# A change to a kernel

A Trainium2 kernel in raw Bass for eight cores. Each change is traced through the code before it is run; then its result is given, and at the end why.

## The inputs

From the reference program:

~~~python
kernel_name = 'mk_seq_postln_d1_jaxref_2048_6a10a5'
~~~

The reference program's inputs, by name, type and shape, before any split over the cores:

~~~text
L0_attn_x: float32 [8, 2048, 2048]
L0_attn_nu_log: float32 [256]
L0_attn_theta_log: float32 [256]
L0_attn_B_re: float32 [256, 2048]
L0_attn_B_im: float32 [256, 2048]
L0_attn_C_re: float32 [2048, 256]
L0_attn_C_im: float32 [2048, 256]
L0_attn_D: float32 [2048]
L0_ffn_norm_w: float32 [2048]
L0_ffn_w_gv: float32 [16384, 2048]
L0_ffn_w_out: float32 [2048, 8192]
~~~

## The kernel

This version passes the check below. Parts that the changes do not touch are left out, as marked.

~~~python
import numpy as np
import ml_dtypes
import concourse.bass as bass
import concourse.mybir as mybir
from concourse.bass_utils import run_bass_kernel_spmd
F32 = mybir.dt.float32
BF16 = mybir.dt.bfloat16
F16 = mybir.dt.float16
F8 = mybir.dt.float8e4
I32 = mybir.dt.int32
AF = mybir.ActivationFunctionType
OP = mybir.AluOpType
AX = mybir.AxisListType
D = 2048
T = 2048
NS = 256
OH = 8192
UN = OH // 128
# ... lines 19 to 21 left out
TWO_PI = 6.283185307179586
RND = 1536.0
# ... lines 24 to 31 stand in the diff
        self.known, self.at, self.n, self.sem = known, {}, {}, {}
    def did(self, sem, *event):
        self.n[sem] = self.n.get(sem, 0) + 1
        if event:
            self.at[event] = (sem, self.n[sem])
        return self.sem[sem], 1
    def landed(self, sem, *event):
        self.n[sem] = self.n.get(sem, 0) + 16
        if event:
            self.at[event] = (sem, self.n[sem])
        return self.sem[sem], 16
    def when(self, *event):
        sem, value = ("vec", 1) if self.known is None else self.known[event]
        return self.sem[sem], value
    def own(self, sem):
        return self.sem[sem], self.n[sem]
def build_program(known=None):
    nc = bass.Bass("TRN2", target_bir_lowering=False)
    C = Count(known)
    did, landed, when, own = C.did, C.landed, C.when, C.own
    x_h = nc.dram_tensor("x", [T, D], F32, kind="ExternalInput").ap()
    B_h = nc.dram_tensor("B", [128, 16, 512], F32, kind="ExternalInput").ap()
    C_h = nc.dram_tensor("C", [128, 4, D], F32, kind="ExternalInput").ap()
    nul_h = nc.dram_tensor("nul", [128, 2], F32, kind="ExternalInput").ap()
# ... lines 56 to 63 stand in the diff
    ones_h = nc.inline_tensor(np.ones((128, 128), np.float32), "ones").ap()
# ... lines 65 to 71 stand in the diff
    arena = nc.alloc_sbuf_tensor("arena", [128, WORDS], F32)
    ps = nc.alloc_psum_tensor("ps", [128, 4096], F32)
    def f32(at, n):
        return arena[:, at:at + n]
    def f16(at, n):
        return arena[:, at:at + n // 2].bitcast(F16)
    def b16(at, n):
        return arena[:, at:at + n // 2].bitcast(BF16)
    def f8(at, n):
        return arena[:, at:at + n // 4].bitcast(F8)
    def bank(k):
# ... lines 83 to 93 stand in the diff
    wtot = col(82)
    stat = [col(108 + 24 * k, 24) for k in range(2)]
# ... lines 96 to 110 left out
    XR = [f32(at, 2048) for at in (24576, 26624, 28672, 30720)]
    cosT = [f32(32768 + nh * 1024, 512) for nh in range(2)]
    sinT = [f32(32768 + nh * 1024 + 512, 512) for nh in range(2)]
    H = b16(34816, 2048).rearrange("p (s t) -> p s t", s=4)
    t1, t2, t3, t4 = (f32(35840 + 512 * k, 512) for k in range(4))
# ... lines 116 to 122 stand in the diff
        return f16(op_at(o, u), 4096)
    BB = [b16(op_at(3, 1), 4096).rearrange("p (a n) -> p a n", a=8),
          b16(op_at(2, 1), 4096).rearrange("p (a n) -> p a n", a=8)]
    QUAD = {(0, 0): 0, (0, 1): 3, (1, 0): 1, (1, 1): 2}
    SX11, SX12, SX21, SS1, SS2 = (f16(28672 + 512 * k, 1024) for k in range(5))
    SX22 = [f16(28672 + 512 * (5 + k), 1024) for k in range(2)]
    SS4 = [f16(28672 + 512 * (7 + k), 1024) for k in range(2)]
    RAW = [f32(33280 + 1024 * k, 1024) for k in range(3)]
    SGN = [f16(36352 + 512 * k, 1024) for k in range(2)]
    dqrep = f32(37376, 2048)
    MX, MN = b16(39424, 2048), b16(40448, 2048)
# ... lines 134 to 144 stand in the diff
    Z = [f32(36864 + 2048 * k, 2048) for k in range(4)]
    TF = [f32(45056, 2048), f32(43008, 2048)]
    HR = [arena[:, 47616 + 1024 * k:47616 + 1024 * (k + 1)] for k in range(3)]
# ... lines 148 to 166 stand in the diff
        s.dma_start(out=c_id, in_=id_h[:]).then_inc(*landed("d_const"))
        s.dma_start(out=c_idh, in_=idh_h[:]).then_inc(*landed("d_const"))
        s.dma_start(out=c_idb, in_=idb_h[:]).then_inc(*landed("d_const"))
        s.dma_start(out=c_ones, in_=ones_h[:]).then_inc(*landed("d_const", "const"))
        s.dma_start(out=iota, in_=iota_h[:]).then_inc(*landed("d_iota", "iota"))
        for i in range(4):
            s.dma_start(out=XR[i], in_=x_h[i * 128:(i + 1) * 128, :]).then_inc(*landed(f"d_xa{i}", "x", 0, i))
# ... lines 174 to 230 stand in the diff
        for i in range(3, 7):
            s.wait_ge(*when("q2", i - 3))
            hrload(i)
        s.wait_ge(*when("am2t", 1))
        for i in range(4):
            s.dma_start(out=Z[i], in_=x1sp[i]).then_inc(*landed(f"d_z{i}", "z1", 0, i))
        for n in range(32):
            c, kq, du = n // 8, n % 8 // 2, n % 2
            if n % 8 == 4 and c:
                for i in range(4):
                    s.wait_ge(*when("out", c - 1, i))
                    s.dma_start(out=Z[i], in_=x1sp[c * 4 + i]).then_inc(*landed(f"d_z{i}", "z1", c, i))
# ... lines 243 to 248 stand in the diff
                    hrload(i)
        for i in range(4):
            for half in range(2):
                s.wait_ge(*when("fin" if half == 0 else "finb", 3, i))
                s.dma_start(out=out_h[(12 + i) * 128:(13 + i) * 128, half * 1024:(half + 1) * 1024],
                            in_=Z[i][:, half * 1024:(half + 1) * 1024]).then_inc(*landed("d_oh", "oh"))
# ... lines 255 to 257 left out
    def pool_program(g):
        for k in range(2):
            g.dma_start(out=BB[k], in_=B_h[:, 8 * k:8 * k + 8, :]).then_inc(*landed(f"d_b{k}", "b", k))
        g.dma_start(out=CB, in_=C_h[:]).then_inc(*landed("d_c", "c"))
        g.wait_ge(*when("rep"))
        g.tensor_scalar(DR, DR, 1.0, None, OP.add).then_inc(*did("pool", "dr"))
        for c in range(NC):
# ... lines 265 to 268 left out
            for i in range(4):
                k = c * 4 + i
                g.wait_ge(*when("x1", c, i))
                g.dma_start(out=x1sp[k], in_=XR[i]).then_inc(*landed(f"d_st{i}", "x1st", c, i))
# ... lines 273 to 277 left out
                if c + 1 < NC and i:
# ... lines 279 to 281 left out
                    g.dma_start(out=XR[i - 1], in_=x_h[r0:r0 + 128, :]).then_inc(
                        *landed(f"d_xb{i - 1}", "x", c + 1, i - 1))
            if c + 1 < NC:
                g.wait_ge(*when("x1st", c, 3))
                g.wait_ge(*own("pool"))
# ... lines 287 to 324 stand in the diff
                k = c * 4 + i
                g.dma_start(out=out_h[k * 128:(k + 1) * 128, :], in_=Z[i]).then_inc(
                    *landed(f"d_out{i}", "out", c, i))
    def act_program(a):
        abs_at = [0]
# ... lines 330 to 336 stand in the diff
            a.wait_ge(*when("xt", c, i, g))
            if c and i == 0 and g == 0:
# ... lines 339 to 342 left out
        def q_evict(c, i, kh):
# ... lines 344 to 347 left out
            a.activation(operand(QUAD[kh, h], u).rearrange("p (a t) -> p a t", a=8)[:, :, i * 128:(i + 1) * 128],
                         bank(6 + kh).bitcast(F16).rearrange("p (a t) -> p a t", a=8), AF.Copy,
                         bias=-RND).then_inc(*did("act", "qe", c, i, kh))
# ... lines 351 to 355 left out
        a.activation(pA, nul, AF.Abs).then_inc(*did("act"))
# ... lines 357 to 372 left out
            a.activation(cosT[nh] if which == 0 else sinT[nh], t3, AF.Sin, scale=-TWO_PI).then_inc(
                *did("act", "trig", k))
# ... lines 375 to 403 stand in the diff
        for c in range(NC):
            a.wait_ge(*when("rep_mm", c))
# ... lines 406 to 411 left out
        abs_sum(NABS)
        def sign(j, qd):
            if j >= UN:
                return
            n = 4 * j + qd
            dst = (SX11, SX12, SX21, SX22[j % 2])[qd]
            a.wait_ge(*when("w", n))
            if n == 0:
                a.wait_ge(*when("th"))
                a.wait_ge(*when("hn", 3, 3))
            if qd == 0 and j:
                a.wait_ge(*when("mm", j - 1, 1))
                a.wait_ge(*when("S3", j - 1))
            elif qd == 1 and j:
                a.wait_ge(*when("mm", j - 1, 2))
                a.wait_ge(*when("S4", j - 1))
            elif qd == 2 and j:
                a.wait_ge(*when("mm", j - 1, 7))
            elif qd == 3 and j >= 2:
                a.wait_ge(*when("mm", j - 2, 4))
            a.activation(dst, RAW[n % 3], AF.Sign, bias=nth).then_inc(*did("act"))
# ... lines 433 to 460 stand in the diff
            if j < UN:
                a.wait_ge(*when("mm", j, 1))
                if j >= 2:
                    a.wait_ge(*when("h2", j - 2, 0))
# ... lines 465 to 498 stand in the diff
            a.activation(HR[i % 3].bitcast(F16), TF[i % 2 if i < 4 else 0], AF.Copy, bias=RND).then_inc(*did("act", "rd", i))
        def root2(c, i):
            a.wait_ge(*when("var2", c, i))
            a.activation(sq2[i], sq2[i], AF.Sqrt).then_inc(*did("act", "root2", c, i))
        def final(c, i):
            a.wait_ge(*when("nm", c, i))
            z_ = Z[i] if c < 3 else Z[i][:, 0:1024]
            a.activation(z_, z_, AF.Identity, bias=nm2[i], scale=rc2[i]).then_inc(*did("act", "fin", c, i))
# ... lines 507 to 530 left out
    def pe_program(t):
        def x_transpose(c, i):
            t.wait_ge(*when("x", c, i))
            for g in range(4):
# ... lines 535 to 537 left out
                for k in range(4):
                    at = (4 * g + k) * 128
                    r = t.transpose(bank(4 + g % 2)[:, k * 128:(k + 1) * 128], XR[i][:, at:at + 128], c_id)
                r.then_inc(*did("pe", "xt", c, i, g))
        def q_transpose(c, i):
            t.wait_ge(*when("q", c, i))
            k0 = c * 4 + i
            for kh in range(2):
                if k0:
                    t.wait_ge(*when("qe", (k0 - 1) // 4, (k0 - 1) % 4, kh))
                for k in range(8):
                    at = (8 * kh + k) * 128
# ... lines 550 to 600 left out
        def gv(j, p):
            dst = pair({1: j % 2, 3: j % 2, 5: j % 2, 6: j % 2, 2: 2, 4: 3, 7: 3}[p])
# ... lines 603 to 607 left out
            r.then_inc(*did("pe", "mm", j, p))
# ... lines 609 to 611 left out
        for j in range(UN + 1):
# ... lines 613 to 637 left out
            if j == 22:
                t.wait_ge(*when("osum"))
                t.matmul(pair(3)[:, 0:1], c_ones, wtot, start=True, stop=True).then_inc(*did("pe", "otot"))
                t.wait_ge(*when("thw"))
# ... lines 642 to 646 left out
        t.wait_ge(*when("c11", UN - 1))
# ... lines 648 to 650 left out
        def s2mm(c):
            t.wait_ge(*when("diag2", c))
            if c == 0:
                t.wait_ge(*when("g12", UN - 2))
            t.matmul(bank(0) if c == 0 else bank(4), c_ones, DG, start=True, stop=True).then_inc(
                *did("pe", "s2mm", c))
        def om(n, p):
# ... lines 658 to 666 stand in the diff
        t.wait_ge(*when("c21", UN - 1))
        for k in range(12):
            r = t.transpose(bank(6 + k // 8).bitcast(BF16)[:, k % 8 * 128:(k % 8 + 1) * 128],
                            MX[:, 512 + k * 128:512 + (k + 1) * 128], c_idb)
        r.then_inc(*did("pe", "mxt", 1))
# ... lines 672 to 678 stand in the diff
                    t.wait_ge(*when("g12", UN - 1))
                if n >= 2:
                    t.wait_ge(*when("a12", n - 2))
                om(n, 1)
            if n:
                t.wait_ge(*when("a22a", n - 1))
                om(n - 1, 3)
                t.wait_ge(*when("a22c", n - 1))
                om(n - 1, 4)
            if n == 32:
                break
            if n == 0:
                t.wait_ge(*when("q2", 3))
                om(n, 2)
            t.wait_ge(*when("C2", m, 2))
            t.wait_ge(*when("a11a", n))
            om(n, 6)
            if n:
# ... lines 697 to 700 left out
                om(n, 2)
            t.wait_ge(*when("C2", m, 4))
            if n:
# ... lines 704 to 709 stand in the diff
    def vec_program(v):
        def after():
            v.wait_ge(*own("vec"))
        v.wait_ge(*when("p2"))
        v.tensor_scalar(pB, pB, 1.0, None, OP.add).then_inc(*did("vec", "v1"))
        v.wait_ge(*when("p3"))
        v.tensor_scalar(pA, nul, 0.0, None, OP.max).then_inc(*did("vec"))
        after()
        v.tensor_tensor(pA, pA, pB, OP.add).then_inc(*did("vec", "v3"))
        v.wait_ge(*when("p7"))
        v.tensor_scalar(gam, gam, -1.0, 1.0, OP.mult, OP.add).then_inc(*did("vec"))
        after()
        v.tensor_scalar(gam, gam, 0.0, None, OP.max).then_inc(*did("vec", "v5"))
        v.wait_ge(*when("theta"))
        v.wait_ge(*when("iota"))
        v.tensor_scalar(thl, thl, 1.0 / TWO_PI, None, OP.mult).then_inc(*did("vec"))
        after()
        for k in range(4):
            nh, which = k // 2, k % 2
            after()
            v.tensor_scalar(t1, iota, thl[:, nh:nh + 1], 0.25 if which == 0 else 0.0, OP.mult, OP.add).then_inc(
                *did("vec"))
            after()
            v.tensor_copy(t2.bitcast(I32), t1).then_inc(*did("vec"))
# ... lines 734 to 736 left out
            v.tensor_copy(t3, t2.bitcast(I32)).then_inc(*did("vec"))
            after()
            v.tensor_tensor(t1, t1, t3, OP.subtract).then_inc(*did("vec"))
            after()
            v.scalar_tensor_tensor(t3, t1, 0.5, t1, OP.is_gt, OP.subtract).then_inc(*did("vec", "frac", k))
        def rotate(c, nh):
# ... lines 743 to 751 left out
            v.scalar_tensor_tensor(t1, br, g, co, OP.mult, OP.mult).then_inc(*did("vec"))
            v.wait_ge(*when("bu", c, 2 + nh))
            v.scalar_tensor_tensor(t2, bi, g, si, OP.mult, OP.mult).then_inc(*did("vec"))
            v.scalar_tensor_tensor(t3, br, g, si, OP.mult, OP.mult).then_inc(*did("vec"))
            v.scalar_tensor_tensor(t4, bi, g, co, OP.mult, OP.mult).then_inc(*did("vec"))
            after()
            v.tensor_tensor(t1, t1, t2, OP.add).then_inc(*did("vec"))
            v.tensor_tensor(t3, t3, t4, OP.subtract).then_inc(*did("vec"))
            after()
            v.tensor_tensor_scan(t2, a_col, t1, 0.0 if c == 0 else car(nh, 0), OP.mult, OP.add).then_inc(*did("vec"))
            v.tensor_tensor_scan(t4, a_col, t3, 0.0 if c == 0 else car(nh, 1), OP.mult, OP.add).then_inc(*did("vec"))
            after()
            v.tensor_tensor(t1, t2, co, OP.mult).then_inc(*did("vec"))
            v.tensor_tensor(t3, t4, si, OP.mult).then_inc(*did("vec"))
# ... lines 766 to 768 left out
            v.tensor_tensor(H[:, nh, :], t1, t3, OP.add).then_inc(*did("vec"))
            v.tensor_tensor(car(nh, 0), t1[:, 511:512], t3[:, 511:512], OP.add).then_inc(*did("vec"))
            after()
            v.tensor_tensor(t1, t4, co, OP.mult).then_inc(*did("vec"))
            v.tensor_tensor(t3, t2, si, OP.mult).then_inc(*did("vec"))
            after()
            v.tensor_tensor(H[:, 2 + nh, :], t1, t3, OP.subtract).then_inc(*did("vec"))
            v.tensor_tensor(car(nh, 1), t1[:, 511:512], t3[:, 511:512], OP.subtract).then_inc(*did("vec", "H", c, nh))
        def norm_stats(c, i):
# ... lines 778 to 780 left out
            v.tensor_tensor(XR[i], XR[i], ps[:, 0:2048], OP.add).then_inc(*did("vec", "z", c, i))
# ... lines 782 to 787 left out
            v.tensor_scalar(sq[k][:, 0:1], mv[k][:, 1:2], EPS, None, OP.add).then_inc(*did("vec"))
            after()
            v.scalar_tensor_tensor(sq[k][:, 1:2], sq[k][:, 0:1], EPS, mv[k][:, 1:2], OP.mult, OP.add).then_inc(
                *did("vec", "var", c, i))
        def norm_apply(c, i):
# ... lines 793 to 796 left out
            v.tensor_tensor(rr[k], sq[k][:, 0:1], rc[k][:, 1:2], OP.mult).then_inc(*did("vec"))
            v.tensor_scalar(XR[i], XR[i], mv[k][:, 0:1], rc[k][:, 0:1], OP.subtract, OP.mult).then_inc(
                *did("vec", "x1", c, i))
        def quantise(c, i):
# ... lines 801 to 804 left out
            v.tensor_reduce(mabs[k], HN, AX.X, OP.max, apply_absolute_value=True).then_inc(*did("vec"))
            after()
            v.tensor_scalar(a_i, mabs[k], rr[k], 1e-5, OP.mult, OP.max).then_inc(*did("vec"))
# ... lines 808 to 810 left out
            v.tensor_scalar(sc[k], tmpc[k], rr[k], QB, OP.mult, OP.mult).then_inc(*did("vec"))
# ... lines 812 to 814 left out
            v.tensor_scalar(Q16, HN, sc[k], RND, OP.mult, OP.add).then_inc(*did("vec", "q", c, i))
# ... lines 816 to 839 left out
        for u in range(2):
            Y11, Y21, Y22, Y12 = (operand(o, u) for o in range(4))
            T1, T2, T4 = (operand(o, u) for o in range(4, 7))
            v.tensor_tensor(T1, Y12, Y11, OP.subtract).then_inc(*did("vec"))
            after()
            v.tensor_tensor(T2, Y22, T1, OP.subtract).then_inc(*did("vec"))
            v.tensor_tensor(Y12, Y22, Y12, OP.subtract).then_inc(*did("vec"))
            after()
            v.tensor_tensor(T4, Y21, T2, OP.subtract).then_inc(*did("vec", "T4"))
        v.wait_ge(*when("abs", NABS - 1))
        v.reduce_sum(wtot, slots, axis=AX.X).then_inc(*did("vec", "wsum"))
        v.wait_ge(*when("wtot"))
        v.tensor_scalar(th, bank(7)[:, 0:1], 1.0 / (D * 2.0 * OH), 1e-5, OP.mult, OP.max).then_inc(*did("vec"))
        after()
        v.tensor_scalar(nth, th, -0.5, None, OP.mult).then_inc(*did("vec"))
        after()
        v.tensor_scalar(th, th, 0.5, None, OP.mult).then_inc(*did("vec", "th"))
        after()
        def qadd(j, qd):
# ... lines 859 to 861 left out
            dst = (SX11, SX12, SX21, SX22[j % 2])[qd]
            v.wait_ge(*when("sg", n))
            v.tensor_tensor(dst, dst, SGN[n % 2], OP.add).then_inc(*did("vec", "qa", n))
        def combos(j):
            after()
            if j:
                v.wait_ge(*when("mm", j - 1, 5))
            v.tensor_tensor(SS1, SX21, SX22[j % 2], OP.add).then_inc(*did("vec", "S1", j))
            after()
            if j:
                v.wait_ge(*when("mm", j - 1, 6))
            v.tensor_tensor(SS2, SS1, SX11, OP.subtract).then_inc(*did("vec", "S2", j))
            v.tensor_tensor(SX21, SX11, SX21, OP.subtract).then_inc(*did("vec", "S3", j))
            after()
# ... lines 876 to 889 stand in the diff
            v.tensor_tensor(MN[:, lo:hi], MN[:, lo:hi], H2[:, lo:hi], OP.min).then_inc(*did("vec"))
            after()
            v.tensor_scalar(MN[:, lo:hi], MN[:, lo:hi], -1.0, None, OP.mult).then_inc(*did("vec"))
            after()
            v.tensor_tensor(MX[:, lo:hi], MX[:, lo:hi], MN[:, lo:hi], OP.max).then_inc(*did("vec", "mx2", part))
        qadd(0, 0)
        v.wait_ge(*when("dqr", 3))
        v.tensor_scalar(dqrep, dqrep, th, 1.0 / QB, OP.mult, OP.mult).then_inc(*did("vec"))
        v.tensor_scalar(dqv, am, th, 1.0 / QB, OP.mult, OP.mult).then_inc(*did("vec", "dqv"))
        qadd(0, 1)
        qadd(0, 2)
        for j in range(UN + 1):
            if j:
                v.wait_ge(*when("mm", j - 1, 7))
                v.wait_ge(*when("u", j - 1))
                v.tensor_tensor(BU, BU, pair(3), OP.add).then_inc(*did("vec", "c22", j - 1))
            if j < UN:
# ... lines 907 to 912 stand in the diff
                v.wait_ge(*when("mm", j - 1, 4))
                v.wait_ge(*when("y", j - 1))
                v.tensor_tensor(BY, BY, pair(3), OP.add).then_inc(*did("vec", "c21", j - 1))
# ... lines 916 to 919 left out
                v.tensor_tensor(H2[:, 0:1024], BY, BS1[(j - 1) % 2], OP.mult).then_inc(*did("vec", "h2", j - 1, 0))
            if j == UN:
# ... lines 922 to 927 stand in the diff
                    v.wait_ge(*when("h2st", j - 2, 1))
                v.tensor_tensor(H2[:, 1024:2048], BU, BG, OP.mult).then_inc(*did("vec", "h2", j - 1, 1))
            if j == UN:
# ... lines 931 to 935 left out
                    v.tensor_copy(MX, H2).then_inc(*did("vec"))
                    v.tensor_copy(MN, H2).then_inc(*did("vec", "mxn", j - 1))
                else:
                    v.tensor_tensor(MX, MX, H2, OP.max).then_inc(*did("vec"))
                    v.tensor_tensor(MN, MN, H2, OP.min).then_inc(*did("vec", "mxn", j - 1))
            v.wait_ge(*when("mm", j, 2))
            v.wait_ge(*when("s1", j))
            v.tensor_tensor(BS1[j % 2], BS1[j % 2], pair(2), OP.add).then_inc(*did("vec", "c11", j))
            after()
# ... lines 945 to 950 stand in the diff
                    *did("vec"))
                after()
# ... lines 953 to 960 stand in the diff
            v.wait_ge(*when("mxt", part))
            for where, k, c in tiles:
                v.tensor_reduce(s2c[:, c * 4:c * 4 + 4],
                                bank(where).bitcast(BF16).rearrange("p (k t) -> p k t", k=8)[:, k:k + 4, :],
                                AX.X, OP.max).then_inc(*did("vec", "am2t", part))
            lo, hi = (0, 4) if part == 0 else (4, 16)
            s_, d_, q_ = s2c[:, lo:hi], dq2[:, lo:hi], dqv[:, lo:hi]
            after()
            v.tensor_tensor(d_, s_, q_, OP.mult).then_inc(*did("vec"))
            after()
            v.tensor_scalar(d_, d_, 1e-5, None, OP.max).then_inc(*did("vec"))
# ... lines 972 to 974 left out
            v.tensor_tensor(s_, s_, q_, OP.mult).then_inc(*did("vec"))
            after()
            v.tensor_scalar(s_, s_, QB, None, OP.mult).then_inc(*did("vec"))
            v.tensor_scalar(d_, d_, thw, 0.5 / QB, OP.mult, OP.mult).then_inc(*did("vec"))
# ... lines 979 to 986 left out
        def scale2(i):
            m = i // 4
            v.wait_ge(*when("hr", i))
            if i == 0:
                v.wait_ge(*when("h2st", UN - 1, 0))
                v.wait_ge(*when("h2st", UN - 1, 1))
# ... lines 993 to 1004 left out
        def whole2(i):
            m, g = i // 4, i % 4
            kh, mm = g // 2, (g % 2) * 4
            v.wait_ge(*when("rd", i))
            if m >= 2:
                v.wait_ge(*when("om", 2 * (m - 2) + 1, 4))
            elif m == 0 and g == 0:
                v.wait_ge(*when("mm", UN - 1, 4))
            for h in range(2):
                src = HR[i % 3].bitcast(F16).rearrange("p (j u h t) -> p j u h t", j=4, u=2, h=2)[:, :, :, h, :]
                dst = xs(m % 2, 2 * h + kh).rearrange("p (j u t) -> p j u t", j=8, u=2)[:, mm:mm + 4, :, :]
                v.tensor_scalar(dst, src, -RND, None, OP.add).then_inc(*did("vec", "q2", i))
        def combos2(m, first):
            X11, X12, X21, X22, S1, S2, S4 = (xs(m % 2, o) for o in range(7))
            after()
            if first:
                v.tensor_tensor(S1, X21, X22, OP.add).then_inc(*did("vec", "C2", m, 1))
                after()
                v.tensor_tensor(S2, S1, X11, OP.subtract).then_inc(*did("vec", "C2", m, 2))
            else:
                v.tensor_tensor(S4, X12, S2, OP.subtract).then_inc(*did("vec", "C2", m, 3))
                v.tensor_tensor(X21, X11, X21, OP.subtract).then_inc(*did("vec", "C2", m, 4))
        def acc(n, h, dh):
            at = (n % 2) * 1024 + dh * 512
            return ACC[:, :, h, at:at + 512]
        def take(n, p, bankpair, h, dh, name, first):
            src = pair(bankpair).rearrange("p (u d) -> p u d", u=2)
            v.wait_ge(*when("om", n, p))
            after()
            if first:
                v.tensor_copy(acc(n, h, dh), src).then_inc(*did("vec", name, n))
            else:
                v.tensor_tensor(acc(n, h, dh), acc(n, h, dh), src, OP.add).then_inc(*did("vec", name, n))
        stat2 = [slots[:, 24 * i:24 * i + 24] for i in range(4)]
        def residual(c, du, i):
# ... lines 1040 to 1042 left out
            v.scalar_tensor_tensor(z_, ACC[:, i // 2, i % 2, du * 1024:(du + 1) * 1024], dq2[:, n:n + 1], z_,
                                   OP.mult, OP.add).then_inc(*did("vec", "res", c, du))
# ... lines 1045 to 1051 left out
            v.tensor_scalar(sq2[i], mv2[i][:, 1:2], EPS / 4, None, OP.add).then_inc(*did("vec", "var2", c, i))
# ... lines 1053 to 1144 left out
        def last_apply(i):
            z_ = Z[i][:, 1024:2048]
            after()
            v.tensor_scalar(z_, z_, rc2[i], nm2[i], OP.mult, OP.add).then_inc(*did("vec", "finb", 3, i))
# ... lines 1149 to 1160 left out
    for name, one in zip(SEMS, held):
        C.sem[name] = one.__enter__()
# ... lines 1163 to 1168 left out
    for one in reversed(held):
        one.__exit__(None, None, None)
    return nc, C.at
_CACHE = {}
def kernel(L0_attn_x, L0_attn_nu_log, L0_attn_theta_log, L0_attn_B_re,
           L0_attn_B_im, L0_attn_C_re, L0_attn_C_im, L0_attn_D,
           L0_ffn_norm_w, L0_ffn_w_gv, L0_ffn_w_out):
    x = np.asarray(L0_attn_x)
    BATCH = x.shape[0]
    if "nc" not in _CACHE:
# ... lines 1179 to 1187 stand in the diff
    c = np.ascontiguousarray(c.T.reshape(4, 128, D).transpose(1, 0, 2))
    nul = np.ascontiguousarray(np.asarray(L0_attn_nu_log).reshape(2, 128).T)
    thl = np.ascontiguousarray(np.asarray(L0_attn_theta_log).reshape(2, 128).T)
    Dv = np.ascontiguousarray(np.broadcast_to(np.asarray(L0_attn_D).reshape(1, D), (128, D)))
    nw = np.ascontiguousarray(np.broadcast_to(np.asarray(L0_ffn_norm_w).reshape(1, D), (128, D)))
    in_maps = []
    for bb in range(BATCH):
        in_maps.append({"x": np.ascontiguousarray(x[bb]), "B": b, "C": c, "nul": nul, "thl": thl,
                        "Dv": Dv, "nw": nw, "wg": wg, "wo": wo})
    res = run_bass_kernel_spmd(nc, in_maps, core_ids=list(range(BATCH)))
    out = np.empty((BATCH, T, D), dtype=np.float32)
# ... lines 1199 to 1201 left out
~~~

## The check

Each version is built for the chip and then run in the instruction-level simulator with its race detector on. The run must end, and the outputs must be finite and agree with the reference within bounds. A version can fail by a data race, a semaphore race, a deadlock, NaN or inf, wrong values, a read of memory that it has not written, or a refusal by the build. The simulator fills memory that was never written with NaN and refuses most reads of bytes that still belong to an earlier tile.

## Change 1, to the kernel above

~~~diff
--- before.py
+++ after.py
@@ -24,8 +24,8 @@
 OPS = {1: 0, 2: 1, 3: 2, 7: 3, 5: 4, 6: 5, 4: 6}
 SEMS = ("vec", "act", "pe", "pool", "d_const", "d_rep", "d_iota", "d_b0", "d_b1", "d_c",
         "d_xa0", "d_xa1", "d_xa2", "d_xa3", "d_xb0", "d_xb1", "d_xb2", "d_xb3",
-        "d_st0", "d_st1", "d_st2", "d_st3", "d_abs0", "d_abs1", "d_abs2", "d_w0", "d_w1", "d_w2", "d_wo",
-        "d_h20", "d_h21", "d_wc", "d_wb0", "d_wb1", "d_hr0", "d_hr1", "d_hr2", "d_z0", "d_z1", "d_z2", "d_z3",
+        "d_st0", "d_st1", "d_st2", "d_st3", "d_abs0", "d_abs1", "d_abs2", "d_abs3", "d_abs4", "d_abs5", "d_abs6", "d_w0", "d_w1", "d_w2", "d_wo0", "d_wo1",
+        "d_h20", "d_h21", "d_wc0", "d_wc1", "d_wa0", "d_wa1", "d_wb0", "d_wb1", "d_hr0", "d_hr1", "d_hr2", "d_z0", "d_z1", "d_z2", "d_z3",
         "d_oh", "d_out0", "d_out1", "d_out2", "d_out3")
 class Count:
     def __init__(self, known):
@@ -56,8 +56,8 @@
     thl_h = nc.dram_tensor("thl", [128, 2], F32, kind="ExternalInput").ap()
     Dv_h = nc.dram_tensor("Dv", [128, D], F32, kind="ExternalInput").ap()
     nw_h = nc.dram_tensor("nw", [128, D], F32, kind="ExternalInput").ap()
-    wg_h = nc.dram_tensor("wg", [UN, 128, 4096], F32, kind="ExternalInput").ap()
-    wo_h = nc.dram_tensor("wo", [32, 128, 4096], F32, kind="ExternalInput").ap()
+    wg_h = nc.dram_tensor("wg", [4 * UN, 128, 1024], F32, kind="ExternalInput").ap()
+    wo_h = nc.dram_tensor("wo", [128, 128, 1024], F32, kind="ExternalInput").ap()
     id_h = nc.inline_tensor(np.eye(128, dtype=np.float32), "ident").ap()
     idh_h = nc.inline_tensor(np.eye(128, dtype=np.float16), "identh").ap()
     idb_h = nc.inline_tensor(np.eye(128, dtype=ml_dtypes.bfloat16), "identb").ap()
@@ -65,7 +65,8 @@
     iota_h = nc.inline_tensor(np.tile(np.arange(1, 513, dtype=np.float32), (128, 1)), "iota").ap()
     x1sp = nc.dram_tensor("x1sp", [16, 128, D], F32, kind="Internal").ap()
     h2sp = nc.dram_tensor("h2sp", [NC, 128, UN, 512], BF16, kind="Internal").ap()
-    wcs = nc.dram_tensor("wcs", [4, 2, 128, 8, 3584], F8, kind="Internal").ap()
+    wca = nc.dram_tensor("wca", [4, 2, 128, 8, 2, 768], F8, kind="Internal").ap()
+    wcb = nc.dram_tensor("wcb", [4, 2, 128, 8, 2, 1024], F8, kind="Internal").ap()
     out_h = nc.dram_tensor("out", [T, D], F32, kind="ExternalOutput").ap()
     h2st = h2sp.rearrange("(u h) p j t -> h p u j t", h=2)
     WORDS = 53184
@@ -83,11 +84,11 @@
         return ps[:, k * 512:(k + 1) * 512]
     def pair(k):
         return ps[:, k * 1024:(k + 1) * 1024]
-    KB = 52480
+    KB = 52352
     c_id, c_ones, c_idh, c_idb = f32(KB, 128), f32(KB + 128, 128), f16(KB + 256, 128), b16(KB + 320, 128)
-    slots = f32(KB + 384, 128)
+    slots = f32(KB + 384, 256)
     def col(k, n=1):
-        return arena[:, KB + 512 + k:KB + 512 + k + n]
+        return arena[:, KB + 640 + k:KB + 640 + k + n]
     nul, thl, pA, pB, mag, gam = col(0, 2), col(2, 2), col(4, 2), col(6, 2), col(8, 2), col(10, 2)
     th, nth, thw, nthw = col(14), col(15), col(16), col(17)
     am, dqv, s2c, dq2 = col(18, 16), col(34, 16), col(50, 16), col(66, 16)
@@ -116,7 +117,7 @@
     DR, NW, HN = f32(37888, 2048), f32(39936, 2048), f32(41984, 2048)
     iota = HN[:, 0:512]
     Q16 = f16(44032, 2048)
-    AB = [f32(45056 + 2048 * k, 2048) for k in range(3)]
+    AB = [f32(45056 + 1024 * k, 1024) for k in range(7)]
     def op_at(o, u):
         return o * 4096 + u * 2048
     def operand(o, u):
@@ -134,11 +135,13 @@
     BS1 = [f32(41472 + 1024 * k, 1024) for k in range(2)]
     BY, BU, BG = (f32(43520 + 1024 * k, 1024) for k in range(3))
     H2 = b16(46592, 2048)
-    WRAW = f32(47616, 2048)
-    QW = f16(49664, 2048)
+    WRAW = [f32(47616 + 1024 * k, 1024) for k in range(2)]
+    QW = [f16(49664 + 512 * k, 1024) for k in range(2)]
     SGW = f16(50688, 1024)
-    CMB = f8(51200, 3584)
-    WB = [f8(7168 * k, 28672).rearrange("p (m o n) -> p m o n", m=8, o=7) for k in range(2)]
+    CMB = [f8(51200 + 448 * k, 1792) for k in range(2)]
+    WA = [f8(7168 * k, 12288).rearrange("p (m c o n) -> p m c o n", m=8, c=2, o=3) for k in range(2)]
+    WBB = [f8(7168 * k + 3072, 16384).rearrange("p (m c o n) -> p m c o n", m=8, c=2, o=4) for k in range(2)]
+    MOVA, MOVB = {1: 0, 2: 1, 6: 2}, {3: 0, 7: 1, 5: 2, 4: 3}
     def xs(b, o):
         return f16(14336 + 7168 * b + 1024 * o, 2048)
     ACC = f32(28672, 8192).rearrange("p (u h d) -> p u h d", u=2, h=2)
@@ -148,19 +151,18 @@
     S2R = [f32(50688 + 512 * k, 512) for k in range(2)]
     DG = f32(51712, 512)
     XO = {1: 0, 2: 1, 7: 2, 4: 3, 5: 4, 6: 5, 3: 6}
-    NABS = 128
-    NWA = 64
-    ITEMS = 64
-    def wpos(j, pos):
+    NABS = 4 * UN
+    NWA = 128
+    def wpos(j, place):
         if j < 22:
-            k = j * 3 + pos
-            return ("sum", k) if k < NWA else None
-        if j >= 23 and pos != 1:
-            first = [k for k in range(ITEMS) if 23 + k * 40 // ITEMS == j]
-            n = 0 if pos == 0 else 1
-            return ("item", first[n]) if n < len(first) else None
-        return None
-    WPLACES = [(j, p) for j in range(UN) for p in range(3) if wpos(j, p)]
+            k = j * 6 + place
+            return [("sum", k)] if k < NWA else []
+        if 23 <= j < 63:
+            lo, hi = (j - 23) * NWA // 40, (j - 22) * NWA // 40
+            places = (0, 2, 3, 5) if hi - lo == 4 else (0, 2, 5)
+            return [("item", lo + places.index(place))] if place in places else []
+        return []
+    WORDER = [one for j in range(UN) for place in range(6) for one in wpos(j, place)]
     def sync_program(s):
         s.dma_start(out=nul, in_=nul_h[:]).then_inc(*landed("d_const"))
         s.dma_start(out=thl, in_=thl_h[:]).then_inc(*landed("d_const"))
@@ -174,57 +176,67 @@
         s.dma_start(out=DR, in_=Dv_h[:]).then_inc(*landed("d_rep"))
         s.dma_start(out=NW, in_=nw_h[:]).then_inc(*landed("d_rep", "rep"))
         for n in range(NABS):
-            if n >= 3:
-                s.wait_ge(*when("abs", n - 3))
-            s.dma_start(out=AB[n % 3], in_=wg_h[n // 2][:, (n % 2) * 2048:(n % 2 + 1) * 2048]).then_inc(
-                *landed(f"d_abs{n % 3}", "ld", n))
+            if n >= 7:
+                s.wait_ge(*when("abs", n - 7))
+            s.dma_start(out=AB[n % 7], in_=wg_h[n]).then_inc(*landed(f"d_abs{n % 7}", "ld", n))
         def wgload(n):
             if n < 4 * UN:
-                s.dma_start(out=RAW[n % 3], in_=wg_h[n // 4][:, (n % 4) * 1024:(n % 4 + 1) * 1024]).then_inc(
+                s.dma_start(out=RAW[n % 3], in_=wg_h[n]).then_inc(
                     *landed(f"d_w{n % 3}", "w", n))
         def woload(i):
-            kind, k = wpos(*WPLACES[i])
-            s.dma_start(out=WRAW, in_=wo_h[k // 2][:, (k % 2) * 2048:(k % 2 + 1) * 2048]).then_inc(
-                *landed("d_wo", "wo", kind, k))
+            if i < len(WORDER):
+                kind, k = WORDER[i]
+                if i >= 2:
+                    s.wait_ge(*when("wused", *WORDER[i - 2]))
+                s.dma_start(out=WRAW[i % 2], in_=wo_h[k]).then_inc(
+                    *landed(f"d_wo{i % 2}", "wo", kind, k))
         s.wait_ge(*when("H", 3, 1))
         s.wait_ge(*when("mix", 3, 3))
         for n in range(3):
             wgload(n)
         s.wait_ge(*when("abs", NABS - 1))
-        s.wait_ge(*when("abs", NABS - 2))
+        for n in range(2, 8):
+            s.wait_ge(*when("abs", NABS - n))
         woload(0)
-        i = 1
+        woload(1)
+        i = 2
         for j in range(-1, UN - 1):
             for qd in range(4):
-                if j >= 0 and qd < 3 and wpos(j, qd):
-                    kind, k = wpos(j, qd)
-                    if i < len(WPLACES):
-                        s.wait_ge(*when("wused", kind, k))
+                for place in ((), (0, 1, 2), (3,), (4,))[qd]:
+                    if j >= 0 and wpos(j, place):
                         woload(i)
-                    i += 1
+                        i += 1
                 s.wait_ge(*when("sg", 4 * (j + 1) + qd))
                 wgload(4 * (j + 1) + qd + 3)
+            if j >= 0 and wpos(j, 5):
+                woload(i)
+                i += 1
+        def waload(n):
+            s.dma_start(out=WA[n % 2].rearrange("p m c o n -> p m (c o n)"),
+                        in_=wca[n % 8 // 2, n % 2].rearrange("p m c n -> p m (c n)")).then_inc(
+                *landed(f"d_wa{n % 2}", "wa", n))
         def wbload(n):
-            kq, du = n % 8 // 2, n % 2
-            for g in range(2):
-                s.dma_start(out=WB[n % 2][:, 4 * g:4 * g + 4].rearrange("p m o n -> p m (o n)"),
-                            in_=wcs[kq, du][:, 4 * g:4 * g + 4, :]).then_inc(
-                    *landed(f"d_wb{n % 2}", "wb", n))
+            s.dma_start(out=WBB[n % 2].rearrange("p m c o n -> p m (c o n)"),
+                        in_=wcb[n % 8 // 2, n % 2].rearrange("p m c n -> p m (c n)")).then_inc(
+                *landed(f"d_wb{n % 2}", "wb", n))
         def hrload(i):
             m, g = i // 4, i % 4
             c, kq = m // 4, m % 4
             j0 = (32 if g >= 2 else 0) + kq * 8 + (g % 2) * 4
             s.dma_start(out=HR[i % 3].bitcast(BF16), in_=h2sp[c][:, j0:j0 + 4, :].rearrange("p j t -> p (j t)")
                         ).then_inc(*landed(f"d_hr{i % 3}", "hr", i))
-        s.wait_ge(*when("wc", ITEMS - 1))
-        s.wait_ge(*when("cmb", ITEMS - 1))
+        s.wait_ge(*when("wc", NWA - 1))
+        s.wait_ge(*when("wc", NWA - 2))
+        s.wait_ge(*when("cmb", NWA - 1))
         s.wait_ge(*when("h2st", UN - 2, 0))
         s.wait_ge(*when("h2st", UN - 2, 1))
         for i in range(3):
             hrload(i)
         s.wait_ge(*when("mm", UN - 1, 2))
+        waload(0)
         wbload(0)
-        s.wait_ge(*when("mm", UN - 1, 4))
+        s.wait_ge(*when("mm", UN - 1, 3))
+        waload(1)
         wbload(1)
         s.wait_ge(*when("h2st", UN - 1, 0))
         s.wait_ge(*when("h2st", UN - 1, 1))
@@ -243,6 +255,9 @@
             if n >= 1 and n + 1 < 32:
                 s.wait_ge(*when("om", n - 1, 4))
                 wbload(n + 1)
+            if n + 2 < 32:
+                s.wait_ge(*when("om", n, 2))
+                waload(n + 2)
             for i in range(7 + n * 2, 9 + n * 2):
                 if i < 64:
                     s.wait_ge(*when("q2", i - 3))
@@ -287,38 +302,45 @@
                 r0 = (c + 1) * 512 + 3 * 128
                 g.dma_start(out=XR[3], in_=x_h[r0:r0 + 128, :]).then_inc(*landed("d_xb3", "x", c + 1, 3))
         def combine(k):
-            q11, q12, q21, q22 = (QW[:, 512 * i:512 * (i + 1)] for i in range(4))
-            cm = [CMB[:, 512 * i:512 * (i + 1)] for i in range(7)]
-            g.wait_ge(*when("wadd", k, 1))
-            if k:
-                g.wait_ge(*when("wc", k - 1))
-            g.tensor_copy(cm[0], q11, saturate=False).then_inc(*did("pool"))
-            g.tensor_copy(cm[1], q21, saturate=False).then_inc(*did("pool"))
-            g.tensor_copy(cm[2], q22, saturate=False).then_inc(*did("pool"))
-            g.tensor_tensor(cm[3], q22, q12, OP.subtract, saturate=False).then_inc(*did("pool"))
-            g.tensor_tensor(cm[4], q12, q11, OP.subtract, saturate=False).then_inc(*did("pool"))
+            q11, q12, q21, q22 = (QW[k % 2][:, 256 * i:256 * (i + 1)] for i in range(4))
+            y11, y21, t2_, y22, t3_, t1_, t4_ = (CMB[k % 2][:, 256 * i:256 * (i + 1)] for i in range(7))
+            g.wait_ge(*when("wadd", k))
+            if k >= 2:
+                g.wait_ge(*when("wc", k - 2))
+            g.tensor_tensor(t1_, q12, q11, OP.subtract, saturate=False).then_inc(*did("pool"))
+            g.tensor_copy(y11, q11, saturate=False).then_inc(*did("pool"))
+            g.tensor_tensor(t3_, q22, q12, OP.subtract, saturate=False).then_inc(*did("pool"))
             g.wait_ge(*own("pool"))
-            g.tensor_tensor(cm[5], q22, cm[4], OP.subtract, saturate=False).then_inc(*did("pool"))
+            g.tensor_tensor(t2_, q22, t1_, OP.subtract, saturate=False).then_inc(*did("pool"))
+            g.tensor_copy(y21, q21, saturate=False).then_inc(*did("pool"))
+            g.tensor_copy(y22, q22, saturate=False).then_inc(*did("pool"))
             g.wait_ge(*own("pool"))
-            g.tensor_tensor(cm[6], q21, cm[5], OP.subtract, saturate=False).then_inc(*did("pool", "cmb", k))
+            g.tensor_tensor(t4_, q21, t2_, OP.subtract, saturate=False).then_inc(*did("pool", "cmb", k))
             g.wait_ge(*own("pool"))
-            mm, du = k // 2, k % 2
-            g.dma_start(out=wcs[mm // 8, du][:, mm % 8, :], in_=CMB).then_inc(*landed("d_wc", "wc", k))
+            mm, du, ch = k // 4, k // 2 % 2, k % 2
+            g.dma_start(out=wca[mm // 8, du][:, mm % 8, ch, :], in_=CMB[k % 2][:, 0:768]).then_inc(
+                *landed(f"d_wc{k % 2}"))
+            g.dma_start(out=wcb[mm // 8, du][:, mm % 8, ch, :], in_=CMB[k % 2][:, 768:1792]).then_inc(
+                *landed(f"d_wc{k % 2}", "wc", k))
         def h2store(j, h):
             g.wait_ge(*when("h2", j, h))
             g.dma_start(out=h2st[h][:, :, j, :], in_=H2[:, h * 1024:(h + 1) * 1024].rearrange(
                 "p (u t) -> p u t", u=2)).then_inc(*landed(f"d_h2{h}", "h2st", j, h))
+        def combine_at(j, place):
+            for kind, k in wpos(j, place):
+                if kind == "item":
+                    combine(k)
         for j in range(UN + 1):
-            if j < UN and wpos(j, 0) and wpos(j, 0)[0] == "item" and j == 23:
-                pass
-            if j:
+            if j:
+                combine_at(j - 1, 5)
                 h2store(j - 1, 0)
-            if j < UN and wpos(j, 0) and wpos(j, 0)[0] == "item":
-                combine(wpos(j, 0)[1])
+            if j < UN:
+                combine_at(j, 0)
             if j:
                 h2store(j - 1, 1)
-            if j < UN and wpos(j, 2) and wpos(j, 2)[0] == "item":
-                combine(wpos(j, 2)[1])
+            if j < UN:
+                combine_at(j, 2)
+                combine_at(j, 3)
         for c in range(NC - 1):
             for i in range(4):
                 g.wait_ge(*when("fin", c, i))
@@ -330,7 +352,7 @@
         def abs_sum(count):
             for n in range(abs_at[0], min(abs_at[0] + count, NABS)):
                 a.wait_ge(*when("ld", n))
-                a.activation(AB[n % 3], AB[n % 3], AF.Abs, accum_out=slots[:, n:n + 1]).then_inc(
+                a.activation(AB[n % 7], AB[n % 7], AF.Abs, accum_out=slots[:, n:n + 1]).then_inc(
                     *did("act", "abs", n))
             abs_at[0] = min(abs_at[0] + count, NABS)
         def x_evict(c, i, g):
@@ -375,29 +397,28 @@
         for i in range(4):
             for g in range(4):
                 x_evict(0, i, g)
-                if g % 2:
-                    abs_sum(1)
+                abs_sum(1)
         for c in range(NC):
-            abs_sum(9)
+            abs_sum(18)
             root(c, 0)
-            abs_sum(2)
+            abs_sum(4)
             root(c, 1)
-            abs_sum(2)
+            abs_sum(4)
             root(c, 2)
             q_evict(c, 0, 0)
             q_evict(c, 0, 1)
-            abs_sum(2)
+            abs_sum(4)
             root(c, 3)
             q_evict(c, 1, 0)
             q_evict(c, 1, 1)
-            abs_sum(2)
+            abs_sum(4)
             q_evict(c, 2, 0)
             q_evict(c, 2, 1)
             for i in range(4):
                 if c + 1 < NC:
                     for g in range(4):
                         x_evict(c + 1, i, g)
-                    abs_sum(2)
+                    abs_sum(4)
                 if i == 0:
                     q_evict(c, 3, 0)
                     q_evict(c, 3, 1)
@@ -433,28 +454,22 @@
             if n >= 2:
                 a.wait_ge(*when("qa", n - 2))
             a.activation(SGN[n % 2], RAW[n % 3], AF.Sign, bias=th).then_inc(*did("act", "sg", n))
-        def wplace(j, pos):
-            if not wpos(j, pos):
-                return
-            kind, k = wpos(j, pos)
-            a.wait_ge(*when("wo", kind, k))
-            if kind == "sum":
-                a.activation(WRAW, WRAW, AF.Abs, accum_out=slots[:, k:k + 1]).then_inc(
-                    *did("act", "wused", kind, k))
-                return
-            if k == 0:
-                a.wait_ge(*when("thw"))
-            else:
-                a.wait_ge(*when("cmb", k - 1))
-            for half in range(2):
-                part = WRAW[:, half * 1024:(half + 1) * 1024]
-                a.activation(QW[:, half * 1024:(half + 1) * 1024], part, AF.Sign, bias=nthw).then_inc(*did("act"))
-                if half:
-                    a.wait_ge(*when("wadd", k, 0))
-                elif k:
-                    a.wait_ge(*when("wadd", k - 1, 1))
-                a.activation(SGW, part, AF.Sign, bias=thw).then_inc(*did("act", "wsg", k, half))
-            C.at["wused", kind, k] = C.at["wsg", k, 1]
+        def wplace(j, place):
+            for kind, k in wpos(j, place):
+                raw = WRAW[WORDER.index((kind, k)) % 2]
+                a.wait_ge(*when("wo", kind, k))
+                if kind == "sum":
+                    a.activation(raw, raw, AF.Abs, accum_out=slots[:, k:k + 1]).then_inc(
+                        *did("act", "wused", kind, k))
+                    continue
+                if k == 0:
+                    a.wait_ge(*when("thw"))
+                if k >= 2:
+                    a.wait_ge(*when("cmb", k - 2))
+                a.activation(QW[k % 2], raw, AF.Sign, bias=nthw).then_inc(*did("act"))
+                if k:
+                    a.wait_ge(*when("wadd", k - 1))
+                a.activation(SGW, raw, AF.Sign, bias=thw).then_inc(*did("act", "wused", kind, k))
         for qd in range(4):
             sign(0, qd)
         for j in range(UN + 1):
@@ -465,34 +480,36 @@
                 if j == 0:
                     a.wait_ge(*when("wsum"))
                 a.activation(BS1[j % 2], pair(j % 2), AF.Copy).then_inc(*did("act", "s1", j))
+            sign(j + 1, 0)
             if j:
                 a.wait_ge(*when("g12", j - 1))
                 a.activation(BG, BG, AF.Silu).then_inc(*did("act", "silu12", j - 1))
             if j == UN:
                 break
             wplace(j, 0)
-            sign(j + 1, 0)
             a.wait_ge(*when("mm", j, 6))
             if j:
                 a.wait_ge(*when("h2", j - 1, 0))
             a.activation(BY, pair(j % 2), AF.Copy).then_inc(*did("act", "y", j))
-            wplace(j, 1)
+            wplace(j, 2)
             sign(j + 1, 1)
             a.wait_ge(*when("g11", j))
             a.activation(BS1[j % 2], BS1[j % 2], AF.Silu).then_inc(*did("act", "silu11", j))
-            wplace(j, 2)
+            wplace(j, 3)
             sign(j + 1, 2)
             a.wait_ge(*when("mm", j, 5))
             if j:
                 a.wait_ge(*when("h2", j - 1, 1))
             a.activation(BU, pair(j % 2), AF.Copy).then_inc(*did("act", "u", j))
             sign(j + 1, 3)
+            wplace(j, 5)
         def s2rep(c):
             a.wait_ge(*when("s2mm", c))
             if c >= 2:
                 a.wait_ge(*when("hs", (c - 1) * 16 - 1))
             else:
-                a.wait_ge(*when("wc", ITEMS - 1))
+                a.wait_ge(*when("wc", NWA - 1))
+                a.wait_ge(*when("wc", NWA - 2))
             a.activation(S2R[c % 2], bank(0) if c == 0 else bank(4), AF.Copy).then_inc(*did("act", "s2r", c))
         def round2(i):
             a.wait_ge(*when("hs", i))
@@ -658,9 +675,12 @@
             dst = pair({1: n % 2, 3: n % 2, 5: n % 2, 6: n % 2, 2: 2, 4: 3, 7: 3}[p])
             x_ = xs(n // 2 % 2, XO[p])
             for mm in range(8):
+                w_ = WA[n % 2][:, mm, :, MOVA[p], :] if p in MOVA else WBB[n % 2][:, mm, :, MOVB[p], :]
                 for u in range(2):
-                    r = t.matmul(dst[:, u * 512:(u + 1) * 512], x_[:, (mm * 2 + u) * 128:(mm * 2 + u + 1) * 128],
-                                 WB[n % 2][:, mm, OPS[p], :], start=(mm == 0 and p in (1, 2, 7)), stop=(mm == 7), skip_group_check=p in (3, 4, 5, 6))
+                    r = t.matmul(dst[:, u * 512:(u + 1) * 512].rearrange("p (c n) -> p c n", c=2),
+                                 x_[:, (mm * 2 + u) * 128:(mm * 2 + u + 1) * 128], w_,
+                                 start=(mm == 0 and p in (1, 2, 7)), stop=(mm == 7),
+                                 skip_group_check=p in (3, 4, 5, 6))
             r.then_inc(*did("pe", "om", n, p))
         s2mm(0)
         t.wait_ge(*when("mx2", 1))
@@ -672,7 +692,7 @@
         for n in range(33):
             m = n // 2
             if n < 32:
-                t.wait_ge(*when("wb", n))
+                t.wait_ge(*when("wa", n))
                 t.wait_ge(*when("q2", 4 * m + 1))
                 if n == 0:
                     t.wait_ge(*when("s2r", 0))
@@ -704,6 +724,7 @@
                 t.wait_ge(*when("a21c", n - 1))
             else:
                 t.wait_ge(*when("am2t", 1))
+            t.wait_ge(*when("wb", n))
             om(n, 7)
             t.wait_ge(*when("a21a", n))
             om(n, 5)
@@ -876,14 +897,17 @@
             if j >= 2:
                 v.wait_ge(*when("mm", j - 2, 3))
             v.tensor_tensor(SS4[j % 2], SX12, SS2, OP.subtract).then_inc(*did("vec", "S4", j))
-        def wadd(j, pos):
-            if not wpos(j, pos) or wpos(j, pos)[0] != "item":
-                return
-            k = wpos(j, pos)[1]
-            for half in range(2):
-                v.wait_ge(*when("wsg", k, half))
-                q_ = QW[:, half * 1024:(half + 1) * 1024]
-                v.tensor_tensor(q_, q_, SGW, OP.add).then_inc(*did("vec", "wadd", k, half))
+        def wadd(j, place):
+            for kind, k in wpos(j, place):
+                if kind == "item":
+                    v.wait_ge(*when("wused", kind, k))
+                    v.tensor_tensor(QW[k % 2], QW[k % 2], SGW, OP.add).then_inc(*did("vec", "wadd", k))
+        def wabs(j, place):
+            for kind, k in wpos(j, place):
+                if kind == "sum":
+                    v.wait_ge(*when("wo", kind, k))
+                    v.tensor_reduce(slots[:, k:k + 1], WRAW[WORDER.index((kind, k)) % 2], AX.X, OP.add,
+                                    apply_absolute_value=True).then_inc(*did("vec", "wused", kind, k))
         def largest(lo, hi, part):
             after()
             v.tensor_tensor(MX[:, lo:hi], MX[:, lo:hi], H2[:, lo:hi], OP.max).then_inc(*did("vec"))
@@ -907,6 +931,7 @@
                 qadd(j, 3)
                 combos(j)
             if j:
+                wadd(j - 1, 5)
                 v.wait_ge(*when("mm", j - 1, 3))
                 after()
                 v.tensor_tensor(BG, pair((j - 1) % 2), dqrep[:, 1024:2048], OP.mult).then_inc(*did("vec", "g12", j - 1))
@@ -922,6 +947,7 @@
                 largest(0, 512, 0)
             if j < UN:
                 wadd(j, 0)
+                wabs(j, 1)
             if j:
                 v.wait_ge(*when("silu12", j - 1))
                 if j >= 2:
@@ -945,6 +971,7 @@
             v.tensor_tensor(BS1[j % 2], BS1[j % 2], dqrep[:, 0:1024], OP.mult).then_inc(*did("vec", "g11", j))
             if j == 22:
                 v.wait_ge(*when("wused", "sum", NWA - 1))
+                v.wait_ge(*when("wused", "sum", NWA - 2))
                 v.reduce_sum(wtot, slots[:, 0:NWA], axis=AX.X).then_inc(*did("vec", "osum"))
                 v.wait_ge(*when("otot"))
                 v.tensor_scalar(thw, pair(3)[:, 0:1], 1.0 / (D * float(OH)), 1e-5, OP.mult, OP.max).then_inc(
@@ -953,8 +980,10 @@
                 v.tensor_scalar(nthw, thw, -0.5, None, OP.mult).then_inc(*did("vec"))
                 after()
                 v.tensor_scalar(thw, thw, 0.5, None, OP.mult).then_inc(*did("vec", "thw"))
+            wadd(j, 2)
             qadd(j + 1, 1)
-            wadd(j, 2)
+            wadd(j, 3)
+            wabs(j, 4)
             qadd(j + 1, 2)
         def scales2(part):
             tiles = [(4, 0, 0)] if part == 0 else [(6, 0, 2), (6, 4, 1), (7, 0, 3)]
@@ -1179,9 +1208,9 @@
         _CACHE["nc"], _CACHE["at"] = build_program(build_program()[1])
     nc = _CACHE["nc"]
     w = np.asarray(L0_ffn_w_gv).reshape(2, UN, 128, 2, 8, 128)[::-1]
-    wg = np.ascontiguousarray(w.transpose(1, 5, 0, 3, 4, 2)).reshape(UN, 128, 4096)
-    w = np.asarray(L0_ffn_w_out).T.reshape(2, 32, 128, 2, 2, 512)
-    wo = np.ascontiguousarray(w.transpose(1, 2, 3, 0, 4, 5)).reshape(32, 128, 4096)
+    wg = np.ascontiguousarray(w.transpose(1, 0, 3, 5, 4, 2)).reshape(4 * UN, 128, 1024)
+    w = np.asarray(L0_ffn_w_out).T.reshape(2, 32, 128, 2, 2, 2, 256)
+    wo = np.ascontiguousarray(w.transpose(1, 3, 5, 2, 0, 4, 6)).reshape(128, 128, 1024)
     b = np.concatenate([np.asarray(L0_attn_B_re), np.asarray(L0_attn_B_im)], 0)
     b = np.ascontiguousarray(b.T.reshape(16, 128, 512).transpose(1, 0, 2))
     c = np.concatenate([np.asarray(L0_attn_C_re), np.asarray(L0_attn_C_im)], 1)
~~~

### Trace

1. Hunks in order.
- SEMS: seven `d_abs`, two each of `d_wo`, `d_wc` and `d_wa`.
- DRAM shapes: `wg` [256,128,1024], `wo` [128,128,1024]; `wcs` split into `wca` (768 columns) and `wcb` (1024).
- Layout: KB 52352, `slots` 256 wide, `AB` seven of 1024 words, `WRAW`/`QW`/`CMB` doubled, `WB` split into `WA` (o=3) and `WBB` (o=4).
- `wpos`/`WORDER`: six places per unit.
- sync: abs, `woload`, `waload`, `wbload`, hr waits.
- pool: `combine` on 256-column quarters, new order with `h2store`.
- act: abs counts, `wplace`, `sign(j+1,0)` moved before silu12.
- pe: `om` takes a strided moving operand and waits on `wa`, then `wb`.
- vec: `wadd`, `wabs`, `osum` waits.
- host: two transposes.

2. Layout. `slots` is 52736..52992, and col base KB+640 = 52992 equals the old 52480+512, so the columns did not move. `stat` ends at 53148, below 53184. `AB[6]` ends at 45056+7168 = 52224, below 52352. `CMB[1]` is 51648..52096, inside the old CMB range. Lines 96 to 110 are left out, so a hidden early tile in 51200..52352 cannot be excluded or asserted.

3. Host order. For `wo`, `transpose(1, 3, 5, 2, 0, 4, 6)` gives k = mm*4 + du*2 + ch, with 256-column pieces ordered (K half, dh). `combine` reads `mm, du, ch = k // 4, k // 2 % 2, k % 2` and q11, q12, q21, q22 in that order. For `wg`, index 4j+qd holds (dim 0, dim 3), the old quarters. Both agree.

4. Operands of the products. CMB order is y11, y21, t2, then y22, t3, t1, t4. `MOVA = {1: 0, 2: 1, 6: 2}` and `MOVB = {3: 0, 7: 1, 5: 2, 4: 3}` pick the same expressions that cm[0], cm[1], cm[5], cm[2], cm[3], cm[4], cm[6] held. Magnitudes reach 8, and such integers are exact in the f8 type. WA is 8·2·3·256 = 12288 bytes = 3072 words; WBB starts at +3072 and takes 4096, together 7168.

5. Abs phase. The load of n waits for `abs` n−7, one DMA in flight per semaphore. Calls on act: 16, then 34 per chunk and 16 more for three chunks, 200 in all; `abs_sum(NABS)` takes the other 56, so 256 slots are filled before `wsum`. `woload(0)` waits on abs 255 and 254..249, covering all seven AB buffers.

6. Weight sums. k = 6j+place; the last is 127 at j=21 place 1, on vector. Places 0,2,3,5 go to act and 1,4 to vector, matching the calls. Does slot 0 get rewritten while `wsum` reads it? Act waits on `wsum` at j==0 before `wplace`, which orders it. `osum` waits on 127 (vector) and 126 (act): complete.

7. Deadlock in the unit loop? The place with index t issues load t+2 after `wused` of t. At j=10: sync takes sg(11,0), places 0,1,2, sg(11,1), place 3, sg(11,2), place 4, sg(11,3), place 5; act and vector run in compatible order. `wabs(10,1)` needs its load from place (9,5), already issued. `sign(11,0)` needs S3(10) from `combos(10)`, which precedes vector's wait on silu12. No cycle shows in the printed lines.

8. Items. j=23: lo=0, hi=3, places 0,2,5; last j=62 ends at k=127, place 5, taken by vector and pool at j=63. QW[k%2] is rewritten after `cmb` k−2, SGW after `wadd` k−1, CMB[k%2] after `wc` k−2. Both stores of one item raise the same `d_wc`, and the event is the full 32, so no partial count passes. Within `combine`, t1 to t2 and t2 to t4 have `own("pool")` waits.

9. First loads of phase two. `waload(0)`/`wbload(0)` follow mm(63,2); words 0..7168 belong to operands 0 and 1 (products 1 and 2). `wbload(1)` now follows mm(63,3) instead of 4; words 7168..14336 belong to operands 1, 2, 3, that is products 2, 3, 7. Product 3 reuses pair(j%2) after product 5's result is taken, and act takes that after `sign(j+1, 2)` has waited on product 7. So 7 precedes 3 in the unrolled order, and the Trainium skill states that matmuls complete in program order. Product 4 uses operand 6, outside the range.

10. Reuse of WBB: `wbload(n + 1)` waits `om` (n−1, 4). Products 3 and 4 of n−1 run in iteration n, and 4 is last of the 7, 5, 3, 4 readers. This holds.

11. Reuse of WA: `s.wait_ge(*when("om", n, 2))` then `waload(n + 2)`, destination WA[n%2]. Its readers are products 1, 2 and 6 of n. Is 2 the last of them? For n=5 the PE order is om(5,1), om(4,3), om(4,4), om(5,6), then in the `if n:` branch om(5,2). Product 2 is last there, so middle trips are safe, as is n=29, the final `waload`.

12. Trip n=0 differs. The PE code is `if n == 0: t.wait_ge(*when("q2", 3)); om(n, 2)`, then waits on `C2` (0,2) and `a11a` 0, and only then `om(n, 6)`. So om(0,2) completes before om(0,6) does, and om(0,6) reads `WA[0][:, mm, :, 2, :]`.

13. What does sync do at n=0? It skips the z reload (n%8 is 0) and the `wbload` guard (n>=1 fails), then waits on om(0,2) and issues `waload(2)`, rewriting all 12288 bytes of WA[0] per partition. Earlier waits in that queue (`q2` 0..3, `am2t`) do not name om(0,6). Nothing makes this DMA follow product 6, and nothing in om(0,6) waits on it: `wa` 2 is waited on at iteration 2. The DMA write and the sixteen matmul reads of op 2 are unordered.

14. Weighing. wca[1,0] lands over the wca[0,0] data that product 6 of n=0 reads, so wrong sums are also possible, depending on timing. The missing order exists on every schedule, though, so the race detector should meet it first. Steps 2 to 10 produced no earlier fault in the printed lines. The forecast is a data race on WA[0] between `waload(2)` and om(0,6).

Verdict before the run: it fails with a data race (chance of passing: 4 in 100).

### Result

The version failed with a data race.

~~~text
RaceCondition: Single-core race (core 0)
WRITE(arena) without proper synchronization with prior op READ(arena) which is PE instruction #8249, but this WRITE is only synchronized with PE instructions through #8247. The current op is SDMA packets on HWDGE queue of SP (qSPDynamicHW) engines 0,1,2,3,4,5,6,7,8,9,10,11,12,13,14,15 (#796 on engine 0).
Prior Instruction I-17414 :  PE Matmult out=[dt.float32@ps_set+512:[[4096, 128], [1, 512]]] in=[dt.float8e4@arena_set+512:[[212736, 128], [768, 2], [1, 256]], dt.float16@arena_set+39040:[[106368, 128], [1, 128]]] start_tensor_calc=False stop_tensor_calc=False tile_size=(128, 128) tile_position=(0, 0) 
Current Instruction I-1625 :  SP DMACopy out=[dt.float8e4@arena_set:[[212736, 128], [1, 12288]]] in=[dt.float8e4@wca_set+3145728:[[12288, 128], [1, 12288]]] queue=qSPDynamicHW mode=Copy oob_is_err=True cce_op=AluOpType.bypass single_packet=False ant_dge_precooked=True  update:S[d_wa0]+=16
~~~

## Trying a fix

Steps 11 to 13 found it: `wca_set+3145728` is `wca[1,0]`, so the write is `waload(2)`; `arena_set+512` is column 2·256 of `WA[0]`, product 6. `om(0, 2)` precedes `om(0, 6)`, so sync must wait for product 6 at n = 0; later trips end with 2.

~~~diff
--- before.py
+++ after.py
@@ -257,5 +257,5 @@
                 wbload(n + 1)
             if n + 2 < 32:
-                s.wait_ge(*when("om", n, 2))
+                s.wait_ge(*when("om", n, 2 if n else 6))
                 waload(n + 2)
             for i in range(7 + n * 2, 9 + n * 2):
~~~

Every `waload(n + 2)` now follows the last of products 1, 2 and 6 of its own trip. The new risk is a deadlock: at n = 0 the loads of hr 7 and 8 also stand behind `om(0, 6)`, which needs `C2` (0, 2) and `a11a` 0. Those need only hr 0 to 3, already issued, unless vector's left-out lines take hr 7 first. A second fault hidden in phase two is also possible, but the printed reuse waits hold. Chance of passing: 84 in 100.

The patched version passed the check.

The run confirms that one wait on `om` (0, 6) orders `waload(2)` and that no deadlock follows; the patched version was not run on a chip. It cures the fault and gives up overlap on trip 0 only: `waload(2)` and hr 7 and 8 now wait for product 6. That `C2` and `a11a` "need only hr 0 to 3" rests partly on left-out lines.

## Why change 1 failed

The rule: a reload must be ordered after every reader of its buffer's old data, on every trip. It is the race detector's, and the Trainium skill's overview also calls unsynchronised access to the same memory a real hazard.

Before the change one `wbload(n + 1)` refilled the whole buffer behind `om` (n−1, 4), which follows the other products of n−1 on every trip. The early gate on product 2 exists only since the split. A chip could multiply by the wrong weights, depending on timing (not run).

The trace in hindsight. The forecast before the first run was right, and by the true cause; steps 12 and 13 decided it.

Step 9 is false where it argues that act takes product 5 "after `sign(j+1, 2)` has waited on product 7". At j=63 the call is `sign(64, 2)`, which returns at `if j >= UN: return` and waits on nothing. For that unit the order of products 7 and 3 lies in left-out lines.

The patched version keeps `wbload(1)` behind `mm` (63, 3) and passes, so that doubt and the ones in steps 2 and 7 are settled for the simulator.

To carry over. When one buffer is split and its reload gated on one product's event, list every reader of that buffer on the first trip separately: a peeled branch such as `if n == 0:` can change which reader is last.
